# A change to a kernel

A Trainium2 kernel in Tile. Each change is traced through the code before it is run; then its result is given, and at the end why.

## The inputs

From the reference program:

~~~python
kernel_name = 'mk_conv_attn_hybrid_d4_conv_nchw128_9806b4'
~~~

The reference program's inputs, by name, type and shape:

~~~text
x: float32 [4, 128, 64, 64]
L0_conv_w_value: float32 [128, 128]
L0_conv_b_value: float32 [128]
L0_conv_w_off: float32 [128, 256]
L0_conv_b_off: float32 [256]
L0_conv_w_out: float32 [128, 128]
L0_conv_b_out: float32 [128]
L0_conv_bn_gamma: float32 [128]
L0_conv_bn_beta: float32 [128]
L0_conv_bn_mean: float32 [128]
L0_conv_bn_var: float32 [128]
L1_conv_lin1_w: float32 [128, 128]
L1_conv_lin1_b: float32 [128]
L1_conv_dw_w: float32 [128, 1, 3, 3]
L1_conv_dw_b: float32 [128]
L1_conv_fc_in_w: float32 [128, 32]
L1_conv_mam_in_w: float32 [2, 32, 257]
L1_conv_mam_conv_w: float32 [2, 192, 4]
L1_conv_mam_conv_b: float32 [2, 192]
L1_conv_mam_dt_bias: float32 [2, 1]
L1_conv_mam_A_log: float32 [2, 1]
L1_conv_mam_D: float32 [2, 1]
L1_conv_mam_norm_w: float32 [2, 64]
L1_conv_mam_out_w: float32 [2, 64, 32]
L1_conv_fc_out_w: float32 [32, 128]
L1_conv_bn_g: float32 [128]
L1_conv_bn_b: float32 [128]
L1_conv_conv4_w: float32 [128, 128]
L1_conv_conv4_b: float32 [128]
L2_attn_theta_attn: float32 [8]
L2_attn_phi_ffn: float32 [8]
L2_attn_w1: float32 [2048, 8]
L2_attn_b1: float32 [2048]
L2_attn_w2: float32 [128, 2048]
L2_attn_b2: float32 [128]
L2_attn_gamma1: float32 [128]
L2_attn_beta1: float32 [128]
L2_attn_gamma2: float32 [128]
L2_attn_beta2: float32 [128]
L2_ffn_router_w: float32 [128, 8]
L2_ffn_router_b: float32 [8]
L2_ffn_expert_w: float32 [8, 128, 128]
L2_ffn_expert_b: float32 [8, 128]
L3_attn_W1: float32 [256, 16]
L3_attn_b1: float32 [16]
L3_attn_w2: float32 [16, 1]
L3_attn_b2: float32 [1]
L3_ffn_router_w: float32 [128, 8]
L3_ffn_router_b: float32 [8]
L3_ffn_expert_w: float32 [8, 128, 128]
L3_ffn_expert_b: float32 [8, 128]
~~~

## The kernel

This version passes the check below. Parts that the changes do not touch are left out, as marked.

~~~python
from contextlib import ExitStack
import concourse.bass as bass
import concourse.tile as tile
from concourse import mybir
from concourse.masks import make_identity
from concourse._compat import with_exitstack
F32 = mybir.dt.float32
I32 = mybir.dt.int32
AF = mybir.ActivationFunctionType
ALU = mybir.AluOpType
AX = mybir.AxisListType
PSUM = bass.MemoryType.PSUM
DRAM = bass.MemoryType.DRAM
P = 128
NB = 4
HW = 64
L = HW * HW
# ... lines 18 to 52 left out
ENDED = mybir.DependencyInfo(mybir.DependencyClass.Sync, mybir.DependencyReason.DATA)
# ... lines 54 to 63 left out
class Kernel:
    def __init__(self, ctx, tc, ins, out):
        self.tc, self.nc, self.ins, self.out = tc, tc.nc, ins, out
        nc = self.nc
        self.const = ctx.enter_context(tc.tile_pool(name="const", bufs=1))
        self.X = self.const.tile([P, NB * L], F32, name="X")
        self.cols = self.const.tile([P, NCOLS], F32, name="cols")
        self.rows = self.const.tile([P, NROWS], F32, name="rows")
        nc.scalar.dma_start(self.cols, ins["cols"])
        nc.scalar.dma_start(self.rows, ins["rows"].partition_broadcast(P))
        self.ident = self.const.tile([P, P], F32, name="ident")
        make_identity(nc, self.ident)
# ... lines 76 to 85 left out
    def load(self, pool, name, shape, view=None, eng=None):
        t = pool.tile(shape, F32, name=f"w_{name}")
        (eng or self.nc.scalar).dma_start(t, self.ins[name] if view is None else view)
        return t
    def layer0(self):
        tc, nc, X = self.tc, self.nc, self.X
        R, R2 = 1, 2
        W, W2 = 2 * R + 3, 2 * R2 + 3
        E = R2 + 1
        NR = HW // 2
        TG = 4
# ... lines 97 to 99 left out
        TW = HW + 2 * E
        NWO = P + NO * G
        with ExitStack() as outer:
            fp = outer.enter_context(tc.tile_pool(name="d0x", bufs=1))
            over = fp.tile([1, 1], I32, name="over")
            with ExitStack() as ctx:
                cp = ctx.enter_context(tc.tile_pool(name="d0c", bufs=1))
                sm = ctx.enter_context(tc.tile_pool(name="d0s", bufs=3))
                vp = ctx.enter_context(tc.tile_pool(name="d0v", bufs=1))
                wp = ctx.enter_context(tc.tile_pool(name="d0w", bufs=1))
                qp = ctx.enter_context(tc.tile_pool(name="d0q", bufs=2))
# ... lines 111 to 116 left out
                for n in range(NB):
                    for h in range(2):
                        s = slice(n * L + h * L // 2, n * L + (h + 1) * L // 2)
                        nc.sync.dma_start(X[:, s], self.ins["x"][n][:, h * L // 2:(h + 1) * L // 2])
# ... lines 121 to 179 left out
                for n in range(NB):
                    tab = dram.tile([TW, TW, P], F32, name=f"tab{n}")
                    tabs.append(tab)
                    side = (E * TW * P) // P
                    for x0 in (0, HW + E):
                        nc.scalar.dma_start(tab[x0:x0 + E].rearrange("x y c -> (x y c)")
                                            .rearrange("(p f) -> p f", p=P), zero[:, 0:side])
# ... lines 187 to 192 left out
                def statistics(n, nc):
                    xn = X[:, n * L:(n + 1) * L]
# ... lines 195 to 228 left out
                def stream(n, q):
                    xs = X[:, n * L:(n + 1) * L].rearrange("p (h t x) -> p t h x", h=2, t=NR)
# ... lines 231 to 235 left out
                def tents(om, m, r):
                    D = 2 * r + 1
# ... lines 238 to 240 left out
                    for d in range(-r, r + 1):
                        if abs(d) == r:
                            k = R2 + r - 1
                            nc.scalar.activation(tent[:, d + r, :], o, AF.Relu, bias=shift[:, k:k + 1],
                                                 scale=float(d // r))
                        else:
                            nc.scalar.activation(ab, o, AF.Abs, bias=shift[:, d + R2:d + R2 + 1])
                            nc.scalar.activation(tent[:, d + r, :], ab, AF.Relu, bias=self.ones[:, 0:1],
                                                 scale=-1.0)
                    return tent
                def weights(om, tent, wt, m, r):
                    D = 2 * r + 1
# ... lines 253 to 258 left out
                    def product(out, kx, d0, d1):
                        sh = [P, D, d1 - d0, C]
                        nc.vector.tensor_tensor(
                            out, tent[:, :, 9 * m + kx * C:9 * m + (kx + 1) * C].unsqueeze(2).to_broadcast(sh),
                            tent[:, d0:d1, kx * C:(kx + 1) * C].unsqueeze(1).to_broadcast(sh), ALU.mult)
                    def add(out, a, b):
                        nc.vector.tensor_tensor(out, a, b, ALU.add)
                    product(Q[:, :, 0:D, :], 0, 0, D)
                    product(Q[:, :, D:N, :], 2, D - 2, D)
                    yield
                    t0 = wp.tile([P, D, D, C], F32, name=f"t0{r}", tag="t0")
                    product(t0, 1, 0, D)
                    add(Q[:, :, 1:D + 1, :], Q[:, :, 1:D + 1, :], t0)
                    t1 = wp.tile([P, D, D - 2, C], F32, name=f"t1{r}", tag="t0")
                    product(t1, 2, 0, D - 2)
# ... lines 274 to 317 left out
                def flags(a):
                    n, q = which(a)
                    om, ts = staged[a][1], columns(n, q)
                    nc.vector.tensor_reduce(wide[:, ts], om[:, 0:18].rearrange("p j t g -> p t j g"),
                                            AX.XY, ALU.max, apply_absolute_value=True)
# ... lines 323 to 359 left out
                def exceptions(n):
# ... lines 361 to 394 left out
                    for u in range(W2):
                        nc.tensor.matmul(ps[:, 0:P], total[:, u, :], self.ident, start=(u == 0), stop=(u == W2 - 1))
# ... lines 397 to 429 left out
                def accumulate(i, s):
                    if s == 0:
                        sums[i] = pa.tile([P, TG * P], F32, name="acc")
                    for u in range(W):
                        nc.tensor.matmul(sums[i], self.ident, products[s][:, u, :],
                                         start=(s == 0 and u == 0), stop=(s == W - 1 and u == W - 1))
                def cast(i):
                    at_ = wp.tile([P, TG * P], F32, name="at_")
                    for k in range(TG):
                        ks = slice(k * P, (k + 1) * P)
                        nc.scalar.activation(at_[:, ks], sums[i][:, ks], AF.Copy,
                                             scale=fine[:, i * TG + k:i * TG + k + 1])
                    return at_
                def turn(i, at_):
                    pT = pt.tile([P, TG * P], F32, name="pT", tag="pt")
                    for k in range(TG):
                        nc.tensor.transpose(pT[:, k * P:(k + 1) * P], at_[:, k * P:(k + 1) * P], self.ident)
                    aT = qp.tile([P, TG * P], F32, name="aT", bufs=4)
                    nc.scalar.copy(aT, pT)
                    turned[i] = aT
                def spread(i, oh):
                    ps = pt.tile([P, TG * P], F32, name="poh", tag="pt")
                    for k in range(TG):
                        nc.tensor.transpose(ps[:, k * P:(k + 1) * P], oh[:, k, :], self.ident)
# ... lines 454 to 456 left out
                def finish(i, oT):
# ... lines 458 to 461 left out
                    nc.scalar.activation(sl, pO, AF.Silu, bias=bbi, scale=bsc)
# ... lines 463 to 467 left out
                ends = {}
                for n in range(NB):
                    for k, qs in ((4, (0, 1)), (5, (2, 3)), (6, (4,)), (7, (5,)), (8, (6, 7))):
                        ends.setdefault(n * NQS + k, []).extend(n * NQS + q for q in qs)
# ... lines 472 to 474 left out
                for r in range(-4, LAST_R + 1):
# ... lines 476 to 498 left out
                    fins = ends.get(r, [])
# ... lines 500 to 507 left out
                    for k in range(W):
# ... lines 509 to 523 left out
                        if stat is not None:
# ... lines 525 to 537 left out
                        if k == 1:
                            if at_ is not None:
                                turn(r - 1, at_)
                        if r > 0:
                            if held is not None:
# ... lines 543 to 547 left out
                        if k == TG - 1 and nxt is not None and nxt < NB * NQS:
# ... lines 549 to 556 left out
                        if extra is not None:
# ... lines 558 to 561 left out
                nc.vector.tensor_reduce(m[:, 0:1], wide, AX.X, ALU.max)
                ps = pr_.tile([P, 512], F32, name="psr")
                nc.tensor.matmul(ps[:, 0:NB], self.ones, cum[:, :, NQS], start=True, stop=True)
                nc.vector.tensor_reduce(m[:, 1:2], ps[:, 0:NB], AX.X, ALU.max)
# ... lines 566 to 569 left out
                nc.tensor.transpose(pm[0:1, 0:P], m[:, 0:1], self.ident)
                mm = cp.tile([1, 1], F32, name="mm")
                nc.vector.tensor_reduce(mm, pm[0:1, 0:P], AX.X, ALU.min)
# ... lines 573 to 576 left out
    def layer0_gather(self):
        tc, nc, X = self.tc, self.nc, self.X
        for n in range(NB):
            for h in range(2):
                s = slice(n * L + h * L // 2, n * L + (h + 1) * L // 2)
                nc.sync.dma_start(X[:, s], self.ins["x"][n][:, h * L // 2:(h + 1) * L // 2])
        with ExitStack() as ctx:
            cp = ctx.enter_context(tc.tile_pool(name="l0c", bufs=1))
            sm = ctx.enter_context(tc.tile_pool(name="l0s", bufs=2))
            qp = ctx.enter_context(tc.tile_pool(name="l0q", bufs=3))
# ... lines 587 to 591 left out
            pd = ctx.enter_context(tc.tile_pool(name="l0pd", bufs=1, space=PSUM))
# ... lines 593 to 640 left out
            for n in range(NB):
                xn = X[:, n * L:(n + 1) * L]
# ... lines 643 to 649 left out
                pg = pd.tile([P, 512], F32, name="pg", tag="pd")
# ... lines 651 to 656 left out
                pg2 = pd.tile([P, 512], F32, name="pg2", tag="pd")
# ... lines 658 to 670 left out
                    ps = pt.tile([P, 4, P], F32, name="ps", tag="pt")
# ... lines 672 to 684 left out
                for q in range(NT // TQ):
# ... lines 686 to 733 left out
                    for h in range(TQ // 4):
                        pT = pd.tile([P, 512], F32, name="pT", tag="pT")
                        for v in range(4):
# ... lines 737 to 747 left out
                            nc.vector.tensor_reduce(
                                acc, gt.rearrange("p (g m c) -> p g c m", g=G, c=CG), AX.X, ALU.add)
                            nc.tensor.transpose(pT[:, v * P:(v + 1) * P],
                                                acc.rearrange("p g c -> p (g c)"), self.ident)
                        aT = qp.tile([P, 512], F32, name="aT", bufs=2)
                        nc.scalar.copy(aT, pT)
                        pO = pd.tile([P, 512], F32, name="pO", tag="pd")
                        nc.tensor.matmul(pO, w_out, aT, start=True, stop=True)
                        sl = qp.tile([P, 512], F32, name="sl", bufs=2)
                        nc.scalar.activation(sl, pO, AF.Silu, bias=bbi, scale=bsc)
# ... lines 758 to 760 left out
    def layer1(self):
        tc, X = self.tc, self.X
# ... lines 763 to 766 left out
        with ExitStack() as ctx:
# ... lines 768 to 784 left out
            for t, name in ((taps, "taps4"), (out_wT, "out_wT"), (fc_out, "fc_out")):
                nc.scalar.dma_start(t, self.ins[name])
# ... lines 787 to 800 left out
            nc.scalar.activation(nA, self.row("A_log"), AF.Exp)
# ... lines 802 to 816 left out
            def lines(n, b):
# ... lines 818 to 829 left out
                for r, k in ([(0, 1), (1, 8)] if b == 0 else [(r0, r1 - r0)]):
                    ps = mm("pslin")
                    c = n * L + r * HW
                    nc.tensor.matmul(ps[:, 0:k * HW], lin1_w, X[:, c:c + k * HW], start=True, stop=True)
# ... lines 834 to 837 left out
            def conv(n, b, k):
                lp = lps[n, b]
                if k == 0:
                    co = gp.tile([P, 8, HW], F32, name="co")
                    cos[n, b] = co
                    nc.scalar.activation(co, lp[:, 0:8, 0:HW], AF.Copy, scale=dw[:, 0:1])
# ... lines 844 to 897 left out
            def turn_b(g):
                q = groups[g]
                ps = mm("psb")
                for j in range(GS):
                    nc.tensor.transpose(ps[:, j * P:(j + 1) * P], q.tm[:, j, 128:256], self.ident)
# ... lines 903 to 906 left out
            def lengths(g):
# ... lines 908 to 910 left out
                nc.scalar.activation(e, e, AF.Exp)
                nc.vector.tensor_scalar(w, e, 1.0, None, ALU.add)
                nc.scalar.activation(lg, w, AF.Ln)
# ... lines 914 to 932 left out
            def sums(g):
# ... lines 934 to 940 left out
                q.cs = small("cs")
                q.tot, q.wd = small("tot"), small("wd")
                nc.vector.tensor_copy(q.cs, ps[:, 0:8].rearrange("p (d j) -> p j d", d=2))
                nc.vector.tensor_copy(q.tot, ps[:, 8:16].rearrange("p (j d) -> p j d", d=2))
                nc.vector.tensor_sub(q.wd, q.tot, q.cs)
            def decays(g):
# ... lines 947 to 949 left out
                nc.scalar.activation(q.ecs, q.cs, AF.Exp)
                nc.scalar.activation(q.wd, q.wd, AF.Exp)
                for dr in range(2):
                    hs = slice(64 * dr, 64 * dr + 64)
                    nc.scalar.activation(q.et[hs, :], q.tot[hs, :, dr], AF.Exp)
# ... lines 955 to 963 left out
            def skips(g):
                q = groups[g]
                xv = q.tm[:, :, 0:128].rearrange("p j (d e) -> p j d e", d=2)
                for dr in range(2):
                    nc.scalar.activation(xv[:, :, dr, :], xv[:, :, dr, :], AF.Copy,
                                         scale=self.row("D")[:, dr:dr + 1])
            def masks(g):
                q = groups[g]
                q.lm = gp.tile([P, 2, GS, P], F32, name="lm")
                for dr in range(2):
# ... lines 974 to 976 left out
                    nc.scalar.activation(q.lm[:, dr].rearrange("p j t -> p (j t)"), ps, AF.Exp)
# ... lines 978 to 1033 left out
            def behind(n, p):
# ... lines 1035 to 1038 left out
                for k in range(2):
                    sq = gp.tile([P, 8, DI], F32, name="sq", tag="sq")
                    nc.gpsimd.tensor_tensor(sq, yk[k], yk[k], ALU.mult)
                    sqs.append(sq)
                yield
                for k in range(2):
                    nc.vector.tensor_reduce(ss[:, 8 * k:8 * k + 8], sqs[k], AX.X, ALU.add)
                yield
                nc.scalar.activation(ss, ss, AF.Ln, bias=self.eps5, scale=1.0 / DI)
                nc.scalar.activation(ss, ss, AF.Exp, scale=-0.5)
                yss = []
                for k in range(2):
# ... lines 1051 to 1053 left out
                    yss.append(ys)
                yield
                turned = []
                for k in range(2):
                    ysf = yss[k].rearrange("p c e -> p (c e)")
                    ps = mm("psyt")
                    for v in range(4):
                        nc.tensor.transpose(ps[:, v * P:(v + 1) * P], ysf[:, v * P:(v + 1) * P], self.ident)
                    yT = gp.tile([P, 512], F32, name="yT")
                    nc.scalar.copy(yT, ps)
                    turned.append(yT)
# ... lines 1065 to 1079 left out
            for G in range(-AHEAD, N + 1):
# ... lines 1081 to 1088 left out
                if G >= 1 and i >= NG // 2:
                    backs.append(behind(n, NG - 1 - i))
                if later:
                    dts = lengths(G + 2)
                for j in range(GS):
# ... lines 1094 to 1100 left out
                    if last is not None and j == 0:
                        co = cos[last]
                        nc.scalar.activation(co, co, AF.Silu, bias=self.col("dw_b"))
                    if j == 0 and (later or soon or last is not None):
                        nc.scalar.preload_act_table_set("natural_log_exp_and_others")
                    if now is not None and j == 0:
# ... lines 1107 to 1135 left out
                    if now is not None:
# ... lines 1137 to 1140 left out
                    if nxt is not None and j == 1:
                        lines(*nxt)
                    if last is not None and j == 2:
# ... lines 1144 to 1146 left out
                    for b in list(backs):
                        if next(b, b) is b:
# ... lines 1149 to 1167 left out
            def gate(k):
# ... lines 1169 to 1175 left out
                nc.vector.scalar_tensor_tensor(X[:, ks], g, 1.0, X[:, ks], ALU.add, ALU.mult)
            def to_tokens(k):
                ps = mm("psf")
                for v in range(4):
                    c = k * 512 + v * P
                    nc.tensor.transpose(ps[:, v * P:(v + 1) * P], X[:, c:c + P], self.ident)
                dst = X[:, k * 512:(k + 1) * 512]
# ... lines 1183 to 1191 left out
    def flip(self):
        tc, nc, X = self.tc, self.nc, self.X
        with ExitStack() as ctx:
            sp = ctx.enter_context(tc.tile_pool(name="flip", bufs=3))
            pp = ctx.enter_context(tc.tile_pool(name="flipp", bufs=4, space=PSUM))
            for k in range(NB * 8):
                ps = pp.tile([P, 512], F32, name="psf")
                for v in range(4):
                    c = k * 512 + v * P
                    nc.tensor.transpose(ps[:, v * P:(v + 1) * P], X[:, c:c + P], self.ident)
# ... lines 1202 to 1207 left out
    def ln_stats(self, pool, t, g, tag=""):
# ... lines 1209 to 1221 left out
        nc.scalar.activation(rstd, rstd, AF.Sqrt, bias=self.eps5, scale=1.0 / P)
# ... lines 1223 to 1229 left out
    def ln_scalar(self, pool, dst, t, g):
# ... lines 1231 to 1234 left out
        for k in range(g):
            nc.scalar.activation(dst[:, k, :], t[:, k, :], AF.Identity, bias=nmr[:, k:k + 1],
                                 scale=rstd[:, k:k + 1])
    def cos(self, pool, dst, src, shape, name):
# ... lines 1239 to 1245 left out
        nc.scalar.activation(dst, dst, AF.Sin, bias=self.halfpi, scale=-1.0)
    def layer2(self):
        tc, nc = self.tc, self.nc
        GT = 8
        T = self.X.rearrange("p (t c) -> p t c", c=P)
        with ExitStack() as ctx:
            cp = ctx.enter_context(tc.tile_pool(name="l2c", bufs=1))
            ap = ctx.enter_context(tc.tile_pool(name="l2a", bufs=2))
            sm = ctx.enter_context(tc.tile_pool(name="l2s", bufs=3))
# ... lines 1255 to 1261 left out
            w1v = self.ins["ffn_w1T"].rearrange("q (m k f) -> q m k f", k=NK, f=P)
# ... lines 1263 to 1297 left out
            def feed(g, x1, q8):
                for h in range(GT // 4):
                    pqt = pq.tile([P, 512], F32, name="pqt")
                    for v in range(4):
                        nc.tensor.transpose(pqt[:, v * P:(v + 1) * P],
                                            q8[:, 4 * h + v, :, :].rearrange("p k q -> p (k q)"), self.ident)
# ... lines 1304 to 1306 left out
                    def hidden(m):
                        phs = []
                        for k in range(NK):
# ... lines 1310 to 1312 left out
                            phs.append(phh)
                        hids = []
                        for k in range(NK):
# ... lines 1316 to 1321 left out
                            hids.append(hid)
# ... lines 1323 to 1336 left out
                    for v in range(4):
                        nc.tensor.transpose(ptt[:, v, :], ff[:, v * P:(v + 1) * P], self.ident)
# ... lines 1339 to 1351 left out
    def moe(self, layer):
        tc, nc = self.tc, self.nc
        GT = 16
        T = self.X.rearrange("p (t c) -> p t c", c=P)
        LAST = P - 1
        with ExitStack() as ctx:
            cp = ctx.enter_context(tc.tile_pool(name=f"m{layer}c", bufs=1))
            sm = ctx.enter_context(tc.tile_pool(name=f"m{layer}s", bufs=2))
            vp = ctx.enter_context(tc.tile_pool(name=f"m{layer}v", bufs=2))
# ... lines 1361 to 1367 left out
            nc.vector.tensor_copy(last, self.ident[:, LAST:P].to_broadcast([P, P]))
# ... lines 1369 to 1377 left out
            nc.scalar.dma_start(ew[LAST:P, :], self.ins[f"expert_b{layer}"].rearrange("e c -> (e c)").unsqueeze(0))
            nc.scalar.dma_start(rw[LAST:P, :], self.ins["rows"][ROW[f"router_b{layer}"]].unsqueeze(0))
            vs = [cp.tile([P, GT, P], F32, name=f"v{i}") for i in range(2)]
            for v in vs:
                nc.gpsimd.memset(v[:, :, LAST:P], 1.0)
# ... lines 1383 to 1389 left out
            def route(g):
# ... lines 1391 to 1394 left out
                nc.vector.scalar_tensor_tensor(nmr, mean, -1.0, rstd, ALU.mult, ALU.mult)
                for k in range(GT):
                    nc.scalar.activation(v[:, k, 0:LAST], t[:, k, 0:LAST], AF.Identity,
                                         bias=nmr[:, k:k + 1], scale=rstd[:, k:k + 1])
                vT = vp.tile([P, GT, P], F32, name="vT")
                for h in range(GT // 4):
                    ps = pv.tile([P, 512], F32, name="psv")
                    for k in range(4):
                        nc.tensor.transpose(ps[:, k * P:(k + 1) * P], v[:, 4 * h + k, :], self.ident)
                    nc.scalar.copy(vT[:, 4 * h:4 * h + 4, :].rearrange("p t c -> p (t c)"), ps)
                psl = pl.tile(sh, F32, name="psl")
                for k in range(GT):
                    nc.tensor.matmul(psl[:, k, :], vT[:, k, :], rw, start=True, stop=True)
                pr = sm.tile(sh, F32, name="pr")
                m = sm.tile([P, GT], F32, name="m")
                nc.vector.tensor_reduce(m, psl, AX.X, ALU.max)
                nc.vector.tensor_tensor(pr, psl, across(m), ALU.subtract)
                nc.scalar.activation(pr, pr, AF.Exp)
                nc.vector.tensor_reduce(m, pr, AX.X, ALU.add)
                nc.vector.reciprocal(m, m)
                nc.vector.tensor_tensor(pr, pr, across(m), ALU.mult)
                gate = sm.tile(sh, F32, name="gate")
                one = sm.tile(sh, F32, name="one")
                mx = sm.tile([P, 2, GT], F32, name="mx")
                rk = sm.tile([P, GT], F32, name="rk")
                for k in range(2):
                    nc.vector.tensor_reduce(mx[:, k, :], pr, AX.X, ALU.max)
                    nc.vector.tensor_tensor(one, pr, across(mx[:, k, :]), ALU.is_equal)
                    nc.vector.tensor_tensor(one, one, rank.unsqueeze(1).to_broadcast(sh), ALU.mult)
                    nc.vector.tensor_reduce(rk, one, AX.X, ALU.max)
                    nc.vector.tensor_tensor(one, one, across(rk), ALU.is_equal)
                    if k == 0:
                        nc.vector.scalar_tensor_tensor(pr, one, -2.0, pr, ALU.mult, ALU.add)
                        nc.vector.tensor_tensor(gate, one, across(mx[:, 0, :]), ALU.mult)
                    else:
                        nc.vector.tensor_tensor(one, one, across(mx[:, 1, :]), ALU.mult)
                        nc.vector.tensor_add(gate, gate, one)
                nc.vector.tensor_add(m, mx[:, 0, :], mx[:, 1, :])
                nc.vector.reciprocal(m, m)
                nc.vector.tensor_tensor(gate, gate, across(m), ALU.mult)
                return g, vT, gate
            def experts(g, vT, gate):
                for k in range(GT):
                    tk = T[:, g * GT + k, :]
                    pex = pe.tile([P, NE, P], F32, name="pex")
                    for h in range(2):
                        nc.tensor.matmul(pex[:, 4 * h:4 * h + 4, :], vT[:, k, :],
                                         ew[:, 512 * h:512 * (h + 1)], start=True, stop=True)
                    x = xp.tile([P, NE, P], F32, name="x", bufs=4)
                    nc.vector.tensor_tensor(x, pex, gate[:, k, :].unsqueeze(2).to_broadcast([P, NE, P]), ALU.mult)
                    if k % 4 == 3:
                        y = xp.tile([P, P], F32, name="y")
                        nc.vector.tensor_reduce(y, x.rearrange("p e c -> p c e"), AX.X, ALU.add)
                        nc.gpsimd.tensor_tensor(tk, tk, y, ALU.add)
                    else:
                        for w in (4, 2, 1):
                            nc.gpsimd.tensor_tensor(x[:, 0:w, :], x[:, 0:w, :], x[:, w:2 * w, :], ALU.add)
                        nc.gpsimd.tensor_tensor(tk, tk, x[:, 0, :], ALU.add)
            held = route(0)
            for g in range(1, NB * NT // GT):
                ahead = route(g)
                experts(*held)
                held = ahead
            experts(*held)
    def attention(self):
        tc, nc = self.tc, self.nc
        T = self.X.rearrange("p (t c) -> p t c", c=P)
        LAST = P - 1
        SETS = ((slice(0, 64), 0, 6), (slice(64, 96), 6, 11), (slice(96, 128), 11, 16))
        LIMIT = 4.0e8
        with ExitStack() as outer:
            dram = outer.enter_context(tc.tile_pool(name="a3d", bufs=1, space=DRAM))
            fp = outer.enter_context(tc.tile_pool(name="a3x", bufs=1))
            kept = dram.tile([P, NB * L], F32, name="kept")
            for n in range(NB):
                nc.sync.dma_start(kept[:, n * L:(n + 1) * L], self.X[:, n * L:(n + 1) * L])
            over = fp.tile([1, 1], I32, name="over")
            with ExitStack() as ctx:
                cp = ctx.enter_context(tc.tile_pool(name="r3c", bufs=1))
                pp = ctx.enter_context(tc.tile_pool(name="r3p", bufs=1, space=PSUM))
# ... lines 1475 to 1480 stand in the diff
                keep = cp.tile([P, P], F32, name="keep")
                nc.gpsimd.memset(keep, 1.0)
                nc.gpsimd.affine_select(out=keep, in_=keep, compare_op=ALU.is_gt, fill=0.0, base=0,
                                        pattern=[[1, P]], channel_multiplier=-1)
                wf = cp.tile([P, P], F32, name="wf")
                wg = cp.tile([P, P], F32, name="wg")
                cw = cp.tile([P, 1], F32, name="cw")
                sb = cp.tile([P, 1], F32, name="sb")
                with tc.tile_pool(name="r3m", bufs=1) as mp:
                    pi = mp.tile([P, 6], I32, name="pi")
                    bits = mp.tile([P, 6], F32, name="bits")
                    nc.gpsimd.iota(pi, pattern=[[0, 6]], base=0, channel_multiplier=1)
                    for k in range(6):
                        nc.vector.tensor_scalar(pi[:, k:k + 1], pi[:, k:k + 1], k, 1,
                                                ALU.arith_shift_right, ALU.bitwise_and)
                    nc.vector.tensor_copy(bits, pi)
                    has = mp.tile([P, 2, 16], F32, name="has")
                    nc.vector.memset(has, 0.0)
                    for hs, a0, a1 in SETS:
                        nc.vector.tensor_copy(has[hs, 0, a0:a1], bits[hs, 0:a1 - a0])
                        nc.vector.tensor_scalar(has[hs, 1, a0:a1], bits[hs, 0:a1 - a0], -1.0, 1.0,
                                                ALU.mult, ALU.add)
                    last = mp.tile([P, P], F32, name="last")
                    nc.vector.tensor_copy(last, self.ident[:, LAST:P].to_broadcast([P, P]))
                    wd = mp.tile([P, 2, 16], F32, name="wd")
                    ps = aux()
                    for k, w in enumerate((w1f, w1g)):
                        nc.tensor.matmul(ps[:, k * 16:(k + 1) * 16], last, w[:, 0:16], start=True, stop=True)
                        nc.vector.tensor_sub(wd[:, k, :], w[:, 0:16], ps[:, k * 16:(k + 1) * 16])
                    sel = mp.tile([16, 4, P], F32, name="sel")
                    ps = aux()
                    for k in range(4):
                        src = has[:, k, :] if k < 2 else wd[:, k - 2, :]
                        nc.tensor.transpose(ps[0:16, k * P:(k + 1) * P], src, self.ident)
                    nc.vector.tensor_copy(sel.rearrange("p k c -> p (k c)"), ps[0:16, :])
                    bl = mp.tile([16, P], F32, name="bl")
                    nc.vector.memset(bl, 0.0)
                    nc.vector.tensor_copy(bl[:, LAST:P], self.col("att_b1")[0:16, :])
                    nc.vector.tensor_add(sel[:, 3, :], sel[:, 3, :], bl)
                    w2 = w2z[0:16, 24:25]
                    ps = aux()
                    nc.tensor.matmul(ps[:, 0:P], sel[:, 2, :], sel[:, 0, :], start=True, stop=True)
                    nc.tensor.matmul(ps[:, P:2 * P], sel[:, 3, :], sel[:, 0, :], start=True, stop=True)
                    nc.tensor.matmul(ps[:, 2 * P:2 * P + 1], sel[:, 1, :], w2, start=True, stop=True)
                    nc.vector.tensor_copy(wf, ps[:, 0:P])
                    nc.vector.tensor_copy(wg, ps[:, P:2 * P])
                    nc.vector.tensor_copy(cw, ps[:, 2 * P:2 * P + 1])
                    ps = aux()
                    nc.tensor.matmul(ps[:, 0:1], self.ones[0:16, :], w2, start=True, stop=True)
                    nc.vector.tensor_add(sb, ps[:, 0:1], self.row("att_b2"))
                bp = ctx.enter_context(tc.tile_pool(name="r3b", bufs=1))
                sp = ctx.enter_context(tc.tile_pool(name="r3t", bufs=1))
                sm = ctx.enter_context(tc.tile_pool(name="r3s", bufs=2))
                rp = ctx.enter_context(tc.tile_pool(name="r3r", bufs=1))
                ep = ctx.enter_context(tc.tile_pool(name="r3e", bufs=3))
                stats = []
                for q in range(NB * NT // 8):
                    stats.append(self.ln_stats(sp, T[:, 8 * q:8 * q + 8, :], 8, q))
                tc.keep_in_program_order(nc.scalar.preload_act_table_set("natural_log_exp_and_others"))
                top = cp.tile([P, NB * 8, 2], F32, name="top")
                vs = [cp.tile([P, 4, P], F32, name=f"v_{q}") for q in range(8)]
                for v in vs:
                    nc.gpsimd.memset(v[:, :, LAST:P], 1.0)
                nc = InOrder(tc)
                pieces = {}
                def prepare(n, q):
                    v = vs[q]
                    for k in range(4):
                        t = n * NT + 4 * q + k
                        mean, rstd = stats[t // 8]
                        nc.vector.tensor_scalar(v[:, k, 0:LAST], T[:, t, 0:LAST], mean[:, t % 8:t % 8 + 1],
                                                rstd[:, t % 8:t % 8 + 1], ALU.subtract, ALU.mult)
# ... lines 1553 to 1568 stand in the diff
                    w = bp.tile([P, 512], F32, name=f"N_{q}")
                    nc.gpsimd.tensor_scalar(w, t, cw, None, ALU.mult)
                    out["N"] = w
                    pieces[n, q] = out
                    yield
                def products(block, side, again, before):
                    den = num = None
                    if block is not None:
                        n, ib, jt = block
                        lo = max(0, jt - 4 * ib)
                        cs = slice(lo * P, 512)
                        dv = D[:, side:side + 3, :]
                        den = pieces[n, ib]["F"], pieces[n, jt // 4]["G"], jt, cs, \
                            D[:, 3 * side, cs], [D[:, k, cs] for k in (1, 2)]
                    if before is not None:
                        n0, ib0, jt0, lo0, cs0, side0, r0 = before
                        n1 = pp.tile([P, 512], F32, name="num1")
                        n2 = pp.tile([P, 2, 512], F32, name="num2")
                        num = pieces[n0, ib0]["F"], pieces[n0, jt0 // 4]["N"], jt0, cs0, \
                            n1[:, cs0], [n2[:, k, cs0] for k in (0, 1)]
                    def product(x, out, row, start=True, stop=True):
                        f, g, t, c = x[0:4]
                        rows = slice(row, row + 32)
                        return nc.tensor.matmul(out, g[rows, t % 4 * P:(t % 4 + 1) * P], f[rows, c],
                                                start=start, stop=stop, skip_group_check=True)
                    between = nc.sync.nop()
                    leads, ends = [], []
# ... lines 1596 to 1611 stand in the diff
                        tc.add_manual_dep(between.ins, op.ins.name, ENDED, reason="one bank, other rows")
                    for op in ends:
                        tc.add_manual_dep(op.ins, between.ins.name, ENDED, reason="one bank, other rows")
# ... lines 1615 to 1621 stand in the diff
                        k1, k2 = 2 * side0, 1 - side0
                        nc.vector.tensor_mul(r0[:, k2:k2 + 2, cs0], r0[:, k2:k2 + 2, cs0], n2[:, :, cs0])
                        nc.vector.tensor_mul(r0[:, k1, cs0], r0[:, k1, cs0], num[4])
                        q = ep.tile([P, 512], F32, name="q", bufs=3)
                        nc.gpsimd.tensor_tensor(q[:, cs0], r0[:, k2, cs0], r0[:, k2 + 1, cs0], ALU.add)
                        nc.gpsimd.tensor_tensor(q[:, cs0], q[:, cs0], r0[:, k1, cs0], ALU.add)
                        out = n0, ib0, jt0, lo0, cs0, q
                    return held, out
                def power(n, ib, jt, lo, cs, q):
                    e = ep.tile([P, 512], F32, name="e")
                    nc.scalar.activation(e[:, cs], q[:, cs], AF.Exp, scale=-2.0, bias=sb)
                    if jt >= 4 * ib:
                        ds = slice(lo * P, (lo + 1) * P)
                        nc.vector.tensor_mul(e[:, ds], e[:, ds], keep)
                    return n, ib, jt, cs, e
                acc = [None]
                def weigh(n, ib, jt, cs, e):
                    if jt == 0:
                        acc[0] = pp.tile([P, 512], F32, name="acc")
                    a = acc[0]
                    nc.tensor.matmul(a[:, cs], pieces[n, jt // 4]["v"][:, jt % 4, :], e[:, cs],
                                     start=(jt == 0), stop=(jt == 4 * ib + 3), skip_group_check=True)
                    if jt < 4 * ib + 3:
                        return
                    aT = ep.tile([P, 512], F32, name="aT", bufs=1)
                    nc.vector.tensor_copy(aT, a)
                    return n, ib, aT
# ... lines 1649 to 1666 stand in the diff
                for _ in prepare(*order[0]):
                    pass
                later = [power, weigh, settle]
                LAG = 2 + len(later)
                waiting = [None, None]
                held = [None] * len(later)
                PARTS, ON_BANK = 5, (1, 2, 3)
                last = [0, False]
                def step(block, parts=()):
                    taken = held[-1] is not None or any(p in ON_BANK for p in parts)
                    side = int(last[0] == 0 and not taken and not last[1])
                    again = side == last[0]
                    last[:] = side, taken
                    new_held, new = products(block, side, again, waiting.pop())
                    waiting.insert(0, new_held)
                    for k in range(len(later)):
                        new, held[k] = (later[k](*held[k]) if held[k] is not None else None), new
                    for _ in parts:
                        next(ahead)
                for k, (n, ib) in enumerate(order):
                    ahead, done = (prepare(*order[k + 1]), 0) if k + 1 < len(order) else (None, PARTS)
                    rounds = 4 * ib + 4
                    first = 4 + LAG if ib == 7 else 0
                    for jt in range(rounds):
                        to = -(-PARTS * max(jt - first + 1, 0) // (rounds - first))
                        step((n, ib, jt), range(done, max(done, to)))
                        done = max(done, to)
                for k in range(LAG):
                    step(None)
                nc = self.nc
                m = cp.tile([P, 1], F32, name="m")
                nc.vector.tensor_reduce(m, top.rearrange("p a b -> p (a b)"), AX.X, ALU.max)
                ps = aux()
                nc.tensor.transpose(ps[0:1, 0:P], m, self.ident)
                mm = cp.tile([1, 1], F32, name="mm")
                nc.vector.tensor_reduce(mm, ps[0:1, 0:P], AX.X, ALU.max)
                nc.vector.tensor_scalar(mm, mm, LIMIT, -1.0, ALU.is_le, ALU.mult)
                nc.vector.tensor_scalar(over, mm, 1.0, None, ALU.add)
            flag = nc.values_load(over, skip_runtime_bounds_check_because="0 or 1, and only compared")
            with tc.If(flag > 0):
                for n in range(NB):
                    nc.sync.dma_start(self.X[:, n * L:(n + 1) * L], kept[:, n * L:(n + 1) * L])
                self.attention_tanh()
    def attention_tanh(self):
        tc, nc = self.tc, self.nc
        T = self.X.rearrange("p (t c) -> p t c", c=P)
        with ExitStack() as ctx:
            cp = ctx.enter_context(tc.tile_pool(name="a3c", bufs=1))
            bp = ctx.enter_context(tc.tile_pool(name="a3b", bufs=1))
            sm = ctx.enter_context(tc.tile_pool(name="a3s", bufs=2))
            hp = ctx.enter_context(tc.tile_pool(name="a3h", bufs=6))
            ep = ctx.enter_context(tc.tile_pool(name="a3e", bufs=3))
            pm = ctx.enter_context(tc.tile_pool(name="a3pm", bufs=1, space=PSUM))
            ps_ = ctx.enter_context(tc.tile_pool(name="a3ps", bufs=3, space=PSUM))
            po = ctx.enter_context(tc.tile_pool(name="a3po", bufs=1, space=PSUM))
            w1f = self.load(cp, "att_w1f", [P, P])
            w1g = self.load(cp, "att_w1g", [P, 8, P])
            w2z = self.load(cp, "att_w2z", [P, 56])
            keep = cp.tile([P, P], F32, name="keep")
            nc.gpsimd.memset(keep, 1.0)
            nc.gpsimd.affine_select(out=keep, in_=keep, compare_op=ALU.is_gt, fill=0.0, base=0,
                                    pattern=[[1, P]], channel_multiplier=-1)
            for n in range(NB):
                tn = T[:, n * NT:(n + 1) * NT, :]
                v1 = bp.tile([P, NT, P + 1], F32, name="v1")
                nc.gpsimd.memset(v1[:, :, P:P + 1], 1.0)
                vT = bp.tile([P, L], F32, name="vT")
                for q in range(4):
                    qs = slice(8 * q, 8 * q + 8)
                    self.ln(sm, v1[:, qs, 0:P], tn[:, qs, :], 8)
                for q in range(8):
                    ps = pm.tile([P, 512], F32, name="psx", tag="psx")
                    for k in range(4):
                        nc.tensor.transpose(ps[:, k * P:(k + 1) * P], v1[:, 4 * q + k, 0:P], self.ident)
                    nc.scalar.copy(vT[:, q * 512:(q + 1) * 512], ps)
                fr = bp.tile([P, L], F32, name="fr")
                for q in range(8):
                    ps = pm.tile([P, 512], F32, name="psx", tag="psx")
                    nc.tensor.matmul(ps, w1f, vT[:, q * 512:(q + 1) * 512], start=True, stop=True)
                    nc.vector.tensor_copy(fr[:, q * 512:(q + 1) * 512], ps)
                gb = bp.tile([P, L // 8], F32, name="gb")
                ps = pm.tile([P, 512], F32, name="psx", tag="psx")
                vT8 = vT.rearrange("p (m j) -> p j m", j=8)
# ... lines 1750 to 1752 left out
                for ib in range(8):
# ... lines 1754 to 1759 left out
                    for jt in range(4 * ib + 4):
                        lo = max(0, jt - 4 * ib)
                        cs = slice(lo * P, 512)
                        sc = ps_.tile([P, 512], F32, name="sc")
                        for r in range(4):
                            for c in range(4):
                                m = 16 * jt + 4 * c + r
                                th = hp.tile([P, 512], F32, name="th")
                                nc.scalar.activation(th[:, cs], fr[:, ib * 512 + lo * P:(ib + 1) * 512],
                                                     AF.Tanh, bias=gb[:, m:m + 1])
                                nc.tensor.matmul(sc[32 * c:32 * c + 32, cs], w2z[:, 24 - 8 * r:56 - 8 * r],
                                                 th[:, cs], start=(r == 0), stop=(r == 3))
                        if held is not None:
                            weigh(*held)
                        e = ep.tile([P, 512], F32, name="e")
                        nc.scalar.activation(e[:, cs], sc[:, cs], AF.Exp, bias=self.row("att_b2"))
# ... lines 1776 to 1780 left out
                    for s in range(4):
                        den = sm.tile([P, 1], F32, name="den")
                        nc.vector.tensor_scalar(den, acc[s][:, P:P + 1], 1e-10, None, ALU.add)
                        nc.vector.reciprocal(den, den)
                        tt = tn[:, 4 * ib + s, :]
                        nc.vector.scalar_tensor_tensor(tt, acc[s][:, 0:P], den, tt, ALU.mult, ALU.add)
@with_exitstack
def tile_conv_attn_hybrid(ctx: ExitStack, tc: tile.TileContext, ins: dict, out: bass.AP):
    k = Kernel(ctx, tc, ins, out)
# ... lines 1790 to 1849 left out
def kernel(**inputs):
# ... lines 1851 to 1854 left out
    arrays, ins = {}, {}
    for name, a in _lay_out(_np, inputs).items():
        arrays[f"in_{name}_dram"] = a
        ins[name] = nc.dram_tensor(f"in_{name}_dram", a.shape, mybir.dt.from_np(a.dtype), kind="ExternalInput").ap()
    out = nc.dram_tensor("out_0_dram", (NB, P, L), F32, kind="ExternalOutput").ap()
    with tile.TileContext(nc) as tc:
        tile_conv_attn_hybrid(tc, ins, out)
    r = _run(nc, [arrays], core_ids=[0])
    return r.results[0]["out_0_dram"].reshape(NB, P, HW, HW)
~~~

## The check

Each version is built for the chip and then run in the instruction-level simulator with its race detector on. The run must end, and the outputs must be finite and agree with the reference within bounds. A version can fail by a data race, a semaphore race, a deadlock, NaN or inf, wrong values, a read of memory that it has not written, or a refusal by the build. The simulator fills memory that was never written with NaN and refuses most reads of bytes that still belong to an earlier tile. Tile gives a tile its slot at its first write; tiles of one tag take their slots in the order in which the code first writes them, while other ready work may be reordered; a deadlock over slots is found when the kernel is built.

## Change 1, to the kernel above

~~~diff
--- before.py
+++ after.py
@@ -1475,6 +1475,24 @@
                 D = pp.tile([P, 4, 512], F32, name="D")
                 def aux():
                     return D[:, 3, :]
+                logs = [None, None, None]
+                uses, wrote = [], [None]
+                def held_to(op, true, false):
+                    for a in true:
+                        tc.add_manual_dep(op.ins, a.ins.name, ENDED, reason="same bank")
+                    for a in false:
+                        if all(a is not b for b in true):
+                            tc.declare_no_dep(op.ins, a.ins, reason="other banks")
+                def some(*ops):
+                    return [a for a in ops if a is not None]
+                def first_set(op, side, operands):
+                    own = side or any(a is wrote[0] for a in operands)
+                    held_to(op, some(logs[side]) + (uses if own else []), some(logs[2]) + uses)
+                def other_sets(op, operands):
+                    own = any(a is wrote[0] for a in operands)
+                    held_to(op, some(logs[2]), [] if own else uses)
+                def aside(op):
+                    held_to(op, some(logs[1]) + uses, some(logs[2]))
                 w1f = self.load(cp, "att_w1f", [P, P])
                 w1g = self.load(cp, "att_w1g", [P, P], view=self.ins["att_w1g"][:, 0, :])
                 w2z = self.load(cp, "att_w2z", [P, 56])
@@ -1553,16 +1571,18 @@
                     yield
                     pd = aux()
                     for k in range(4):
-                        nc.tensor.transpose(pd[:, k * P:(k + 1) * P], v[:, k, :], self.ident)
+                        aside(nc.tensor.transpose(pd[:, k * P:(k + 1) * P], v[:, k, :], self.ident))
                     vT = rp.tile([P, 512], F32, name="vT", bufs=1)
-                    nc.vector.tensor_copy(vT, pd)
+                    uses[:] = [nc.vector.tensor_copy(vT, pd)]
+                    wrote[0] = None
                     yield
                     out = {"v": v}
                     for k, (to, m) in enumerate((("F", wf), ("G", wg))):
                         ps = aux()
-                        nc.tensor.matmul(ps, m, vT, start=True, stop=True)
+                        aside(nc.tensor.matmul(ps, m, vT, start=True, stop=True))
                         t = bp.tile([P, 512], F32, name=f"{to}_{q}")
-                        nc.scalar.activation(t, ps, AF.Exp, scale=2.0)
+                        uses[:] = [nc.scalar.activation(t, ps, AF.Exp, scale=2.0)]
+                        wrote[0] = t
                         out[to] = t
                         yield
                         nc.vector.tensor_reduce(top[:, 8 * n + q, k:k + 1], t, AX.X, ALU.max)
@@ -1596,16 +1616,22 @@
                     for x, row in ((den, 0), (num, 32)):
                         if x is not None:
                             leads.append(product(x, x[4], row, stop=False))
+                            if x is den:
+                                first_set(leads[-1], side, den[0:2])
                     def ready(x):
                         if x is not None:
                             for k in range(2):
-                                product(x, x[5][k], 64 + 32 * k)
+                                op = product(x, x[5][k], 64 + 32 * k)
+                                if x is den:
+                                    other_sets(op, den[0:2])
                     ready(num)
                     if again:
                         ready(den)
                     for x, row in ((num, 0), (den, 32)):
                         if x is not None:
                             ends.append(product(x, x[4], row, start=False))
+                            if x is den:
+                                first_set(ends[-1], side, den[0:2])
                     if not again:
                         ready(den)
                     for op in leads:
@@ -1615,7 +1641,7 @@
                     held = out = None
                     if den is not None:
                         r = rp.tile([P, 3, 512], F32, name="r", bufs=4)
-                        nc.scalar.activation(r[:, :, cs], dv[:, :, cs], AF.Ln)
+                        logs[side] = logs[2] = nc.scalar.activation(r[:, :, cs], dv[:, :, cs], AF.Ln)
                         nc.scalar.activation(r[:, :, cs], r[:, :, cs], AF.Exp, scale=-1.0)
                         held = n, ib, jt, lo, cs, side, r
                     if num is not None:
@@ -1649,18 +1675,20 @@
                 def settle(n, ib, aT):
                     z = aux()
                     for s in range(4):
-                        nc.tensor.transpose(z[:, s * P:(s + 1) * P], aT[:, s * P:(s + 1) * P], self.ident)
+                        aside(nc.tensor.transpose(z[:, s * P:(s + 1) * P], aT[:, s * P:(s + 1) * P], self.ident))
                     z = z.rearrange("p (s c) -> p s c", c=P)
                     den = sm.tile([P, 4], F32, name="den")
-                    nc.vector.tensor_scalar(den, z[:, :, LAST], 1e-10, None, ALU.add)
+                    uses[:] = [nc.vector.tensor_scalar(den, z[:, :, LAST], 1e-10, None, ALU.add)]
+                    wrote[0] = None
                     nc.vector.reciprocal(den, den)
                     zl = sm.tile([P, 4], F32, name="zl")
-                    nc.vector.tensor_reduce(zl, z[:, :, 0:LAST], AX.X, ALU.add)
+                    uses.append(nc.vector.tensor_reduce(zl, z[:, :, 0:LAST], AX.X, ALU.add))
                     nc.vector.tensor_mul(zl, zl, den)
                     t0 = n * NT + 4 * ib
                     for s in range(4):
                         tt = T[:, t0 + s, 0:LAST]
-                        nc.vector.scalar_tensor_tensor(tt, z[:, s, 0:LAST], den[:, s:s + 1], tt, ALU.mult, ALU.add)
+                        uses.append(nc.vector.scalar_tensor_tensor(
+                            tt, z[:, s, 0:LAST], den[:, s:s + 1], tt, ALU.mult, ALU.add))
                     tl = T[:, t0:t0 + 4, LAST]
                     nc.vector.tensor_sub(tl, tl, zl)
                 order = [(n, q) for n in range(NB) for q in range(8)]
~~~

### Trace

1. The hunks, in order.
- Hunk 1 adds bookkeeping after `def aux()`: `logs` (three entries), `uses`, `wrote`, and the helpers `held_to`, `some`, `first_set`, `other_sets`, `aside`. It touches only dependency edges.
- Hunk 2 (`prepare`): the transposes and the F and G matmuls, all into bank 3 of `D`, go through `aside`. Their readers are stored in `uses`, and `wrote[0]` becomes `None` or `t`.
- Hunk 3 (`products`): the den products go through `first_set` (bank 0 or 3) or `other_sets` (banks 1 and 2).
- Hunk 4: the `Ln` is stored in `logs[side]` and `logs[2]`.
- Hunk 5 (`settle`): four transposes into bank 3 go through `aside`, and six vector reads of `z` go into `uses`.
- No buffer, shape, tag or index moves.

2. Banks. `D` is [P,4,512] fp32, so 512 × 4 = 2048 bytes per row, one bank each. `aux` is `D[:, 3, :]`, bank 3. Side 0: `D[:, 3 * side, cs]` is bank 0 and the `Ln` reads `D[:, 0:3]`. Side 1: the first product is in bank 3 and the `Ln` reads `D[:, 1:4]`. Banks 1 and 2 serve both sides. Here a removed edge is harmless only if the pair shares neither a bank nor bytes of another tile that one of them writes, or stays ordered another way.

3. Direction of the added edges. Existing code has `add_manual_dep(between.ins, op.ins.name, ...)` for leads and `(op.ins, between.ins.name, ...)` for ends. The ends must follow the leads, so the first argument waits for the second. `held_to` writes `(op.ins, a.ins.name)`: the new product waits for the older reader. Every `a` was traced before `op`, so these edges add no cycle to program order.

4. `first_set`, side 0. Does bank 0 still wait for its last reader? True is `some(logs[0])`; false is `logs[2]` plus `uses`. If the newest `Ln` was side 0, both names hold one object and `all(a is not b for b in true)` keeps it from being declared away. If it was side 1, it reads banks 1 to 3, disjoint from bank 0, and `logs[0]` is still forced. The `uses` read bank 3. The memory in `D` is covered.

5. The same removal could drop a read-after-write on operands. A product reads `F` of `ib` and `G` of `jt // 4`, and the activation in `uses` writes one of them as `t`. The removal is per instruction pair, so it would take that edge too. `own = side or any(a is wrote[0] ...)` catches the case: `uses` then goes to true.
F's activation after G is traced: `uses[:]` now holds only G's activation, so nothing declares F's away and its tracked edge stays. The vT copy and the settle reads write no product operand, so `wrote[0] = None` is right there. The `Ln` writes only `r`, which no product reads.

6. `first_set`, side 1. Bank 3 has two kinds of reader: the previous side-1 `Ln` and the aux readers. True is `logs[1]` plus all `uses`, since `side` is 1. False leaves only a side-0 `Ln`, which reads banks 0 to 2. Aux readers older than `uses` come transitively, because each `aside` write waited on them before the present `uses` were made.

7. `other_sets`. Banks 1 and 2 are read by every `Ln`; true is `logs[2]`, the newest. Earlier ones precede it on ScalarE, whose queue the Trainium skill calls strict FIFO, and the products between them waited as well. False drops `uses` (bank 3) unless `own`; with `own` nothing is declared and the tracked operand edge stays.

8. `aside`. Writes to bank 3 wait for `logs[1]` and `uses`, dropping a newest `Ln` that is not `logs[1]`, hence side 0 on banks 0 to 2. The F and G matmuls read `vT`, written by the vector copy. For F that copy is in `uses`, hence true. For G, `uses` is F's activation, so the copy's tracked edge is untouched. Settle's transposes read `aT`, whose vector copy is never in `uses` and never declared away.

9. Run by hand. `prepare(*order[0])` runs first: `logs` all None, `uses` empty, then the vT copy, then F, then G. The setup's aux readers are never in `uses`, so their tracked edges stay.
Step (0,0,0): `last` is [0, False]; with no bank part taken, side = 1. The bank 3 product waits for G's activation. `other_sets` finds `G` equal to `wrote[0]` and drops nothing. `logs[1]` and `logs[2]` become this `Ln`.
Step (0,0,1): `last[0]` is 1, so side = 0. Bank 0 has no earlier reader; the side-1 `Ln` is dropped, and banks 1 and 2 wait for it.

10. A middle trip with parts. `range(done, ...)` holding 1, 2 or 3 sets `taken`, forcing side 0, and `last[1]` forces side 0 in the next step too. The parts run after `products`, so their `aside` writes follow that step's side-0 `Ln`, dropped correctly, and wait for any earlier `logs[1]`. When settle and a part share a step, settle fills all six `uses` first, and the transposes in `prepare` wait for all six. The `+ uses` builds copies, so the in-place `uses[:] =` cannot alter an earlier list.

11. Could ScalarE and VectorE meet in bank 3? The Trainium skill's PSUM page says two engines on one bank and quadrant at once raise an error, reads included. A side-1 `Ln` waits for its product, which waits for `uses`. A later aux reader waits for its transposes, which wait for `logs[1]`. The pair is always separated. A side-0 `Ln` beside a vector read of bank 3 is on other banks.

12. TensorE writes from different row tiles into one bank. The row-0 lead and row-32 end are still separated by `between`. The next lead in bank 0 follows `logs[0]`, which read the earlier end's result; in bank 3 it follows `logs[1]` and `uses`, which read every previous full-height write. Banks 1 and 2 take rows 64 and 96 respectively, never another row tile. The num banks are unchanged.

13. The tail. After the last `step(None)`, `aux()` is used with plain `self.nc`; nothing is declared there, so tracked edges order it after the last `Ln` and settle reads. Slots: `F_q` and `G_q` are rewritten for the next image by activations that `held_to` never receives as `op`, so their waits on old products stay.

14. Do the calls return objects with `.ins`? `op.ins` on matmul results through `InOrder` is already used. For transpose, vector and scalar calls the wrapper lies in left-out lines, and the definition of `declare_no_dep` is not printed; no guess is made. No operand changed.

15. Weighing. Every removed edge joins accesses to different banks with no shared operand, and every shared-bank pair is forced or still tracked. The riskiest new access is the side-0 product into bank 0 while the newest activation may have written its `G`; `any(a is wrote[0] for a in operands)` closes it. The forecast is a pass, with the remaining doubt on the unseen wrapper and the builder's handling of declared non-dependencies.

Verdict before the run: it passes the check (chance of passing: 85 in 100).

### Result

The version passed the check. It also gave the right result on a Trainium2 chip.

## Why change 1 passed

A near version failed with a data race:

~~~text
RaceCondition: Single-core race (core 0)
WRITE(G_0_52435) without proper synchronization with prior op READ(G_0_52435) which is PE instruction #5320, but this WRITE is only synchronized with PE instructions through #5319.
Prior Instruction I-52441 :  PE Matmult out=[dt.float32@D_52006_set:[[2048, 128], [1, 512]]] in=[dt.float32@F_0_52431_set:[[512, 32], [1, 512]], dt.float32@G_0_52435_set:[[512, 32], [1, 128]]] start_tensor_calc=True stop_tensor_calc=False tile_size=(32, 128) tile_position=(0, 0)  update:S[PE_49]++1
[cut]
~~~

From that version to this one (the hunks that bear on the fault; 4 others are left out):

~~~diff
--- before.py
+++ after.py
@@ -1477,5 +1477,5 @@
                     return D[:, 3, :]
                 logs = [None, None, None]
-                uses = []
+                uses, wrote = [], [None]
                 def held_to(op, true, false):
                     for a in true:
@@ -1486,8 +1486,10 @@
                 def some(*ops):
                     return [a for a in ops if a is not None]
-                def first_set(op, side):
-                    held_to(op, some(logs[side]) + (uses if side else []), some(logs[2]) + uses)
-                def other_sets(op):
-                    held_to(op, some(logs[2]), uses)
+                def first_set(op, side, operands):
+                    own = side or any(a is wrote[0] for a in operands)
+                    held_to(op, some(logs[side]) + (uses if own else []), some(logs[2]) + uses)
+                def other_sets(op, operands):
+                    own = any(a is wrote[0] for a in operands)
+                    held_to(op, some(logs[2]), [] if own else uses)
                 def aside(op):
                     held_to(op, some(logs[1]) + uses, some(logs[2]))
@@ -1580,4 +1583,5 @@
                         t = bp.tile([P, 512], F32, name=f"{to}_{q}")
                         uses[:] = [nc.scalar.activation(t, ps, AF.Exp, scale=2.0)]
+                        wrote[0] = t
                         out[to] = t
                         yield
@@ -1614,5 +1618,5 @@
                             leads.append(product(x, x[4], row, stop=False))
                             if x is den:
-                                first_set(leads[-1], side)
+                                first_set(leads[-1], side, den[0:2])
                     def ready(x):
                         if x is not None:
~~~

The weak point is a den product that writes bank 0 and reads a `G` just written by the activation in `uses`. Bank 0 shares nothing with that activation's bank 3 read, so `first_set` would declare the pair independent. The declaration covers the whole instruction pair, so the read of `G` would lose its order too. `wrote[0] = t` and `own = side or any(a is wrote[0] for a in operands)` prevent this by moving `uses` to the forced list.

The first trip needs it. For `step((0, 0, 0), range(0, 2))`, part 1 is in `ON_BANK`, so `taken` is True and `side` is 0. The near version had `(uses if side else [])`, which is empty there, and dropped G's activation.

Its message fits. I-52441 writes `D`, reads `F_0_52431` and `G_0_52435`, and has `tile_position=(0, 0)` and `stop_tensor_calc=False`, so it is a den lead. The WRITE of `G_0_52435` is synchronized only through #5319, and the read is #5320. The writer's own line is not printed, but the only instruction in the code that writes a `G` tile is the `Exp` in `prepare`, so the read was free to run ahead of it. The rule comes from the code and the message: for the pair of a dropped edge that nothing else orders, different banks are not enough; it must also share no bytes of another tile that one of them writes.

The trace in hindsight. Step 5 decided it: it found the lost operand edge, and the near version's message bears it out.

Step 9 is false in part, first at "with no bank part taken, side = 1". `to` is 2 at `jt` 0, parts 0 and 1 run, part 1 is in `ON_BANK`, so side is 0. "The bank 3 product waits" is false too: the lead writes bank 0 and waits through `wrote[0]`. At (0,0,1) "`last[0]` is 1" is false: `last` is [0, True], and side is 0 because part 2 runs and `last[1]` is set. "Bank 0 has no earlier reader" there is false: the first `Ln` is `logs[0]`. "`logs[1]` and `logs[2]` become this `Ln`" should name `logs[0]`, and no "side-1 `Ln`" exists there to drop.

Step 8's "For F that copy is in `uses`" and "For G, `uses` is F's activation" do not hold on every trip: where `settle` runs just before the part, as at (0,2,4) for F and (0,1,4) for G, `uses` holds settle's reads. This is harmless, since the copy's tracked edge is then never declared away.

Step 14 left the wrapper and `declare_no_dep` open; the run settles that they work here. The chip run gave the right result.

To carry over. When a change declares two instructions independent because they use different PSUM banks, check every other tile they share, above all an operand that one writes and the other reads, on each side the loop can choose.
